# A change to a kernel

A Trainium2 kernel in Tile for eight cores. Each change is traced through the code before it is run; then its result is given, and at the end why.

## The inputs

From the reference program:

~~~python
kernel_name = 'mk_hybrid_d1_jaxref_r8_a8eea0'
~~~

The reference program's inputs, by name, type and shape, before any split over the cores:

~~~text
L0_attn_a_x: bfloat16 [1, 2048, 128]
L0_attn_a_Wq: bfloat16 [128, 128]
L0_attn_a_bq: bfloat16 [128]
L0_attn_a_Wk: bfloat16 [128, 8]
L0_attn_a_bk: bfloat16 [8]
L0_attn_a_Wv: bfloat16 [128, 8]
L0_attn_a_bv: bfloat16 [8]
L0_attn_a_Wo: bfloat16 [128, 128]
L0_attn_a_bo: bfloat16 [128]
L0_attn_b_W_toP: bfloat16 [128, 64]
L0_attn_b_W_U: bfloat16 [128, 64, 4]
L0_attn_b_W_F: bfloat16 [128, 64]
L0_attn_b_W_V: bfloat16 [64, 4]
L0_attn_b_W_lam: bfloat16 [64, 64]
L0_attn_b_B_mat: bfloat16 [64, 64]
L0_attn_b_C_mat: bfloat16 [64, 64]
L0_attn_b_W_fromP: bfloat16 [64, 128]
L0_ffn_sim_matrix: bfloat16 [128, 16]
L0_ffn_gates: bfloat16 [16]
L0_ffn_q_proj: bfloat16 [16, 128, 128]
L0_ffn_k_proj: bfloat16 [16, 128, 128]
L0_ffn_v_proj: bfloat16 [16, 128, 128]
L0_ffn_o_proj: bfloat16 [16, 128, 128]
~~~

## The kernel

This version passes the check below. Parts that the changes do not touch are left out, as marked.

~~~python
import numpy as np
import ml_dtypes
import concourse.bass as bass
import concourse.tile as tile
from concourse import mybir
from concourse.kernels.custom_comms.mesh import tile_mesh_allgather_device
F32 = mybir.dt.float32
F32R = mybir.dt.float32r
F16 = mybir.dt.float16
BF = mybir.dt.bfloat16
ALU = mybir.AluOpType
ACTF = mybir.ActivationFunctionType
AX = mybir.AxisListType
GROUPS = [list(range(8))]
T, D, NB = 2048, 128, 16
E = 16
def input_shard_spec():
    return {}
def _tables():
# ... lines 20 to 36 left out
    tri64 = (k % 64 <= q).astype(np.float32)
# ... lines 38 to 50 left out
def bc(ap, shape):
    return ap.to_broadcast(list(shape))
def exact(tc, I, out, tabs):
    nc = tc.nc
    V, S, PE, SP = nc.vector, nc.scalar, nc.tensor, nc.sync
    cf_d, csz_d, mk_d = tabs
    from contextlib import ExitStack
    with ExitStack() as es:
        cp = es.enter_context(tc.sbuf_pool(name="x_const", bufs=1))
        wk = es.enter_context(tc.sbuf_pool(name="x_work", bufs=1))
# ... lines 61 to 77 left out
        SP.dma_start(out=tri[:], in_=mk_d[:, 0, 7, :])
        V.tensor_copy(out=trf[:], in_=tri[:])
# ... lines 80 to 82 left out
        V.tensor_scalar(out=band[:, 15, :], in0=ops[:, 0:128], scalar1=0.5, scalar2=-3.0e38, op0=ALU.is_lt, op1=ALU.mult)
# ... lines 84 to 87 left out
        V.tensor_reduce(out=ind[:], in_=idf[:].rearrange("p (h d) -> p h d", d=8), axis=AX.X, op=ALU.add)
        def sqrt_inv(o, v, bias, scale=1.0):
# ... lines 90 to 108 left out
        def softmax_av(qT, KT, Vv, width, scale, b):
            for j in range(4):
                PE.matmul(ops[:, j * 512:(j + 1) * 512], lhsT=qT, rhs=KT[:, j * 512:(j + 1) * 512], start=True, stop=True)
            P = wk.tile([128, NB, 128], F32, name="x_P")
# ... lines 113 to 134 left out
        def mm(lhsT, rhs, n, rows=128):
# ... lines 136 to 138 left out
        with ExitStack() as st:
# ... lines 140 to 169 left out
            with tc.For_i(0, NB, 1) as b:
                qb = wk.tile([128, 128], F32, name="x_qb")
                V.tensor_copy(out=qb[:].unsqueeze(1), in_=Qa[:, bass.ds(b, 1), :])
                qT = tr(qb[:], "x_qT")
                ob = wk.tile([128, 128], F32, name="x_oa")
                with tc.For_i(0, 16, 1) as h:
                    qh = wk.tile([128, 128], F32, name="x_qh")
                    V.tensor_scalar(out=qh[:], in0=qT[:], scalar1=ind[:, bass.ds(h, 1)], scalar2=None, op0=ALU.mult)
                    o = softmax_av(qh[:], KTa, Va, 8, float(1.0 / np.sqrt(8.0)), b)
                    V.tensor_copy(out=ob[:, bass.ds(h * 8, 8)], in_=o[:, 0:8])
                oT = tr(ob[:], "x_oT")
                y = wk.tile([128, 128], F32, name="x_y")
                V.tensor_tensor(out=y[:], in0=mm(oT[:], W[:, 144:272], 128), in1=bi[:, 144:272], op=ALU.add)
                V.tensor_tensor(out=X[:, bass.ds(b, 1), :], in0=X[:, bass.ds(b, 1), :], in1=y[:].unsqueeze(1), op=ALU.add)
        def ffn():
            with ExitStack() as st:
                fp = st.enter_context(tc.sbuf_pool(name="x_ffn", bufs=1))
                Wf = {}
                for nm in "qkvo":
                    Wf[nm] = fp.tile([128, E, 128], F32, name="x_W" + nm)
                    b_ = wk.tile([128, E, 128], BF, name="xb_p", tag="xb", bufs=2)
                    SP.dma_start(out=b_[:], in_=I["ffn_%s_proj" % nm][:, :, :].rearrange("e c h -> c e h"))
                    V.tensor_copy(out=Wf[nm][:], in_=b_[:])
                simb = fp.tile([128, E], BF, name="x_simb")
                gb = fp.tile([128, E], BF, name="x_gb")
                SP.dma_start(out=simb[:], in_=I["ffn_sim_matrix"][:, :])
                SP.dma_start(out=gb[:], in_=bc(I["ffn_gates"][:].unsqueeze(0), (128, E)))
                simf = fp.tile([128, E], F32, name="x_simf")
                sq = fp.tile([128, E], F32, name="x_sq")
                sg = fp.tile([128, E], F32, name="x_sg")
                ones = fp.tile([128, 128], F32, name="x_ones")
                V.memset(ones[:], 1.0)
                V.tensor_copy(out=simf[:], in_=simb[:])
                V.tensor_tensor(out=sq[:], in0=simf[:], in1=simf[:], op=ALU.mult)
                sqrt_inv(sq[:], mm(ones[:], sq[:], E), c[:, 1:2])
                V.tensor_tensor(out=simf[:], in0=simf[:], in1=sq[:], op=ALU.mult)
                S.activation(out=sg[:], in_=gb[:], func=ACTF.Exp, scale=-1.0)
                V.tensor_scalar(out=sg[:], in0=sg[:], scalar1=1.0, scalar2=None, op0=ALU.add)
# ... lines 208 to 211 left out
                RWf = fp.tile([128, NB, E], F32, name="x_RWf")
                with tc.For_i(0, NB, 1) as b:
# ... lines 214 to 217 left out
                    V.tensor_reduce(out=ri[:, 0:1], in_=xq[:], axis=AX.X, op=ALU.add)
                    sqrt_inv(ri[:, 0:1], ri[:, 0:1], c[:, 1:2])
                    lg = wk.tile([128, E], F32, name="x_lg")
                    V.scalar_tensor_tensor(out=lg[:], in0=mm(xnT[:], simf[:], E), scalar=ri[:, 0:1], in1=sg[:], op0=ALU.mult, op1=ALU.subtract)
# ... lines 222 to 226 left out
                    ex = wk.tile([128, E], F32, name="x_ex")
                    S.activation(out=ex[:], in_=lg[:], func=ACTF.Exp, bias=ri[:, 1:2])
                    tm = wk.tile([128, E], F32, name="x_tm")
# ... lines 230 to 232 left out
                    rw = wk.tile([128, E], F32, name="x_rw")
                    V.scalar_tensor_tensor(out=rw[:], in0=tm[:], scalar=ri[:, 2:3], in1=ex[:], op0=ALU.mult, op1=ALU.add, accum_out=ri[:, 3:4])
                    V.reciprocal(out=ri[:, 3:4], in_=ri[:, 3:4])
                    V.tensor_scalar(out=rw[:], in0=rw[:], scalar1=ri[:, 3:4], scalar2=None, op0=ALU.mult)
                    V.tensor_copy(out=RWf[:, bass.ds(b, 1), :], in_=rw[:].unsqueeze(1))
                    acc = wk.tile([128, 3, 128], F32, name="x_acc")
                    V.memset(acc[:], 0.0)
                    for e in range(E):
                        p = pp.tile([128, 512], F32, name="x_p3", tag="W")
                        for i, nm in enumerate("qkv"):
                            PE.matmul(p[:, i * 128:(i + 1) * 128], lhsT=xnT[:], rhs=Wf[nm][:, e, :], start=True, stop=True)
                        V.scalar_tensor_tensor(out=acc[:].rearrange("p a b -> p (a b)"), in0=p[:, 0:384], scalar=rw[:, e:e + 1],
                                               in1=acc[:].rearrange("p a b -> p (a b)"), op0=ALU.mult, op1=ALU.add)
                    for i, dst in ((0, QTf), (1, KTf)):
                        t = tr(acc[:, i, :], "x_tqk%d" % i)
                        V.tensor_copy(out=dst[:, bass.ds(b * 128, 128)], in_=t[:])
                    V.tensor_copy(out=Vf[:, bass.ds(b, 1), :], in_=acc[:, 2:3, :])
                with tc.For_i(0, NB, 1) as b:
                    qT = wk.tile([128, 128], F32, name="x_qT2")
                    V.tensor_copy(out=qT[:], in_=QTf[:, bass.ds(b * 128, 128)])
                    o = softmax_av(qT[:], KTf, Vf, 128, float(1.0 / np.sqrt(128.0)), b)
                    oT = tr(o[:], "x_oT2")
                    rw = wk.tile([128, 1, E], F32, name="x_rw2")
                    V.tensor_copy(out=rw[:], in_=RWf[:, bass.ds(b, 1), :])
                    y = wk.tile([128, 128], F32, name="x_y2")
                    V.tensor_copy(out=y[:].unsqueeze(1), in_=X[:, bass.ds(b, 1), :])
                    for e in range(E):
                        V.scalar_tensor_tensor(out=y[:], in0=mm(oT[:], Wf["o"][:, e, :], 128), scalar=rw[:, 0, e:e + 1], in1=y[:],
                                               op0=ALU.mult, op1=ALU.add)
                    V.tensor_copy(out=X[:, bass.ds(b, 1), :], in_=y[:].unsqueeze(1))
        ffn()
        with ExitStack() as st:
            sp_ = st.enter_context(tc.sbuf_pool(name="x_ssm", bufs=1))
            def ld(src, shape, name):
                t = sp_.tile(list(shape), F32, name="x_" + name)
                b_ = wk.tile(list(shape), BF, name="xb_" + name, tag="xb", bufs=2)
                SP.dma_start(out=b_[:], in_=src)
                V.tensor_copy(out=t[:], in_=b_[:])
                return t
            Wt = ld(I["attn_b_W_toP"][:, :], (128, 64), "toP")
            WF = ld(I["attn_b_W_F"][:, :], (128, 64), "WF")
            U = ld(I["attn_b_W_U"][:, :, :].rearrange("d p a -> d (p a)"), (128, 256), "U")
            Vv = ld(bc(I["attn_b_W_V"][:, :].flatten().unsqueeze(0), (128, 256)), (128, 256), "WV")
            lamW = ld(I["attn_b_W_lam"][:, :], (64, 64), "lamW")
            Bm = ld(I["attn_b_B_mat"][:, :], (64, 64), "Bm")
            Cm = ld(I["attn_b_C_mat"][:, :], (64, 64), "Cm")
            fP = ld(I["attn_b_W_fromP"][:, :], (64, 128), "fP")
            V.tensor_tensor(out=U[:], in0=U[:], in1=Vv[:], op=ALU.mult)
            us = sp_.tile([128, 64], F32, name="x_us")
            V.tensor_reduce(out=us[:], in_=U[:].rearrange("d (p a) -> d p a", a=4), axis=AX.X, op=ALU.add)
            V.tensor_tensor(out=Wt[:], in0=Wt[:], in1=us[:], op=ALU.add)
            car = sp_.tile([64, 1], F32, name="x_car")
            V.memset(car[:], 0.0)
            def sigm(src, name):
                g = wk.tile([64, 128], F32, name=name)
                V.tensor_scalar(out=g[:], in0=src, scalar1=-80.0, scalar2=None, op0=ALU.max)
                S.activation(out=g[:], in_=g[:], func=ACTF.Exp, scale=-1.0)
                V.tensor_scalar(out=g[:], in0=g[:], scalar1=1.0, scalar2=None, op0=ALU.add)
                V.reciprocal(out=g[:], in_=g[:])
                return g
            with tc.For_i(0, NB, 1) as b:
# ... lines 294 to 299 left out
                V.tensor_tensor_scan(out=s[:], data0=lam[:], data1=mm(Bm[:], t[:], 128, 64), initial=car[:], op0=ALU.mult, op1=ALU.add)
                V.tensor_copy(out=car[:], in_=s[:, 127:128])
                V.tensor_tensor(out=t[:], in0=mm(Cm[:], s[:], 128, 64), in1=t[:], op=ALU.add)
                y = wk.tile([128, 128], F32, name="x_y3")
                V.tensor_tensor(out=y[:], in0=mm(t[:], fP[:], 128), in1=xb[:], op=ALU.add)
                V.tensor_copy(out=X[:, bass.ds(b, 1), :], in_=y[:].unsqueeze(1))
        ffn()
        Xb = cp.tile([128, NB, 128], BF, name="x_Xb")
        V.tensor_copy(out=Xb[:], in_=X[:])
        SP.dma_start(out=out[0, :, :].rearrange("(b p) c -> p b c", p=128), in_=Xb[:])
def kernel(tc, ins, outs):
    nc = tc.nc
    V, S, G, PE, SP = nc.vector, nc.scalar, nc.gpsimd, nc.tensor, nc.sync
    out = outs[0]
    I = {k.replace("L0_", ""): v for k, v in ins.items()}
# ... lines 315 to 320 left out
    gp = tc.sbuf_pool(name="good", bufs=1)
# ... lines 322 to 324 left out
    with es:
        cp = es.enter_context(tc.sbuf_pool(name="const", bufs=1))
        wk = es.enter_context(tc.sbuf_pool(name="work", bufs=2))
        one = es.enter_context(tc.sbuf_pool(name="one", bufs=1))
        msA = es.enter_context(ExitStack())
        msA.enter_context(tc.manual_schedule(engines={mybir.EngineType.SP, mybir.EngineType.DVE, mybir.EngineType.PE, mybir.EngineType.Activation, mybir.EngineType.Pool}))
        xsrc = I["attn_a_x"][0, :, :].rearrange("(b p) c -> p b c", p=128)
# ... lines 332 to 335 left out
        bia = cp.tile([128, 356], BF, name="bia")
        csz = cp.tile([128, 24, 8], F32, name="csz")
        identf_t = cp.tile([128, 128], F32, name="identf")
        S.preload_act_table_set("natural_log_exp_and_others")
        S.dma_start(out=cb[:], in_=cb_d[:, :])
        S.dma_start(out=Wraw[:, 20:148], in_=I["attn_a_Wq"][:, :])
        S.dma_start(out=Wraw[:, 0:8], in_=I["attn_a_Wk"][:, :])
        for i in range(4):
            (SP if i < 3 else S).dma_start(out=x_sb[:, 4 * i:4 * i + 4, :], in_=xsrc[:, 4 * i:4 * i + 4, :])
        SP.dma_start(out=Wraw[:, 12:20], in_=I["attn_a_Wv"][:, :])
        for nm, a, b in (("attn_a_bk", 0, 8), ("attn_a_bv", 12, 20), ("attn_a_bq", 20, 148)):
# ... lines 347 to 352 stand in the diff
        for k in range(2):
            SP.dma_start(out=xo[:, k:k + 1, :], in_=xsrc[:, bass.ds(offs[k], 1), :])
        identf = identf_t[:]
        cenf = cp.tile([128, 128], F32, name="cenf")
        ident = cb[:, 0:128]
# ... lines 358 to 364 stand in the diff
        W64 = cp.tile([64, 64 + 64 + 64 + 128], BF, name="W64")
        hot = cp.tile([128, 16], F32, name="hot")
        lamB = cp.tile([128, 128], BF, name="lamB")
        G.memset(lamB[:], 0.0)
        mask = cp.tile([128, 2, 8, 128], BF, name="mask")
        Wp = {}
        for nm in ("q", "k", "v", "o"):
            Wp[nm] = cp.tile([128, E, 128], BF, name="Wp_" + nm)
        def warmer(pool, tag="warm"):
            w = pool.tile([128, 512], F32, name="warm", tag=tag)
            def run(n):
                for _ in range(n):
                    PE.matmul(w[:], lhsT=ident, rhs=x_sb[:, 0:4, :].rearrange("p a b -> p (a b)"), start=True, stop=True)
            return run
        eps = cp.tile([128, 4], F32, name="eps")
        ones_b = cp.tile([128, 128], BF, name="ones_b")
        ones_f = cp.tile([128, 128], F32, name="ones_f")
        QTOK = cp.tile([128, 16, 64], BF, name="QTOK")
# ... lines 383 to 390 stand in the diff
        V.memset(eps[:, 3:4], 1.0)
        V.memset(ones_b[:], 1.0)
        V.memset(ones_f[:], 1.0)
        V.memset(KZ[:], 0.0)
        V.memset(QTOK[:, :, 48:64], 0.0)
# ... lines 396 to 409 stand in the diff
        for i in range(4):
            xT_ps = pO.tile([128, 1024], BF, name="xT_ps%d" % i, tag="o%d" % i)
            for j in range(4):
                PE.transpose(xT_ps[:, j * 128:(j + 1) * 128], x_sb[:, 4 * i + j, :], ident)
            if i == 2:
                S.copy(out=Wc[:], in_=Wc_ps[:, 0:212])
                S.copy(out=Wcf[:], in_=Wc_ps[:, 0:212])
                G.tensor_tensor(out=Wl[:], in0=Wcf[:], in1=Wc[:], op=ALU.subtract)
            S.copy(out=xT[:, 4 * i:4 * i + 4, :], in_=xT_ps[:, 0:512].rearrange("p (b c) -> p b c", c=128))
            if i == 1:
                pidP = nc.partition_id(engines=[ET.PE])
                wr3 = Wc_ps[:, 148:212].rearrange("p (h d) -> p h d", d=4)
                for dst, src in ((Wc_ps[:, 0:8], Wraw[:, 0:8]), (Wc_ps[:, 8:10], Wraw[:, 2:4]), (Wc_ps[:, 10:12], Wraw[:, 0:2]),
                                 (Wc_ps[:, 12:148], Wraw[:, 12:148]), (wr3[:, :, 0:2], wq3[:, :, 2:4]), (wr3[:, :, 2:4], wq3[:, :, 0:2])):
# ... lines 424 to 428 left out
        rz = cp.tile([128, 24], F32, name="rz")
        V.tensor_tensor(out=d1[:], in0=st[:, :, 1], in1=st[:, :, 4], op=ALU.subtract)
        V.tensor_tensor(out=d2[:], in0=st[:, :, 2], in1=st[:, :, 5], op=ALU.add)
        V.scalar_tensor_tensor(out=d1[:], in0=d1[:], scalar=32.0, in1=d1[:], op0=ALU.mult, op1=ALU.mult)
        V.tensor_tensor(out=d2[:], in0=d2[:], in1=d1[:], op=ALU.add)
# ... lines 434 to 440 stand in the diff
            for z in zs:
                b = 7 - z if z < 8 else z - 8
                PE.matmul(kv3[:, z, 0:20], lhsT=xT[:, b, :], rhs=W[:, 0:20], start=(z == 8 and W is Wc), stop=(W is Wl), skip_group_check=True)
        xTo = cp.tile([128, 2, 128], BF, name="xTo")
        for k in range(2):
            V.tensor_copy(out=xTo[:, k:k + 1, :], in_=xT[:, bass.ds(offs[k], 1), :])
        rso = cp.tile([128, 2], F32, name="rso")
        cso = cp.tile([128, 2, 8], F32, name="cso")
        bq3 = bia[:, 20:148].rearrange("p (h d) -> p h d", d=8)
        br3 = bia[:, 148:212].rearrange("p (h d) -> p h d", d=4)
        for dst, src in ((bia[:, 8:10], bia[:, 2:4]), (bia[:, 10:12], bia[:, 0:2]),
                         (br3[:, :, 0:2], bq3[:, :, 2:4]), (br3[:, :, 2:4], bq3[:, :, 0:2])):
            G.tensor_copy(out=dst, in_=src)
        q_ps = pO.tile([128, 512], F32, name="q_ps", tag="o1")
        for k in range(2):
            PE.matmul(q_ps[:, k * 192:(k + 1) * 192], lhsT=xTo[:, k, :], rhs=Wc[:, 20:212], start=True, stop=False)
# ... lines 457 to 466 stand in the diff
        qt = cp.tile([128, 2, 2, 16, 4], F32, name="qt")
        kr = cp.tile([128, 24, 2, 4], F32, name="kr")
        Vw = cp.tile([128, 17, 34], F32R, name="Vw")
        Vd = cp.tile([128, 2, 34], F32R, name="Vd")
        q0 = qn[:, :, 0:128].rearrange("p k (h d) -> p k h d", d=8)
        qr0 = qn[:, :, 128:192].rearrange("p k (h d) -> p k h d", d=4)
        def qsb(k):
# ... lines 474 to 486 stand in the diff
            V.tensor_copy(out=KZ[:, a:b, c:c + 16].rearrange("p s (r d) -> p s r d", d=8),
                          in_=bc(kv[:, a:b, 0:8].unsqueeze(2), (128, b - a, 2, 8)))
        for a, b, c in zr:
            V.tensor_tensor(out=KZ[:, a:b, c + 16:c + 24], in0=kv[:, a:b, 0:8], in1=KZ[:, a:b, c:c + 8], op=ALU.subtract)
        V.tensor_tensor(out=q0[:, :, :, 0:4], in0=qt[:, 0], in1=qt[:, 1], op=ALU.add)
        for k in range(2):
# ... lines 493 to 503 stand in the diff
        G.tensor_copy(out=Vw[:], in_=VZ[:, bass.ds(7 - pid, 17), :])
# ... lines 505 to 530 stand in the diff
        SP.dma_start(out=WtF[:, 64:128], in_=I["attn_b_W_F"][:, :])
        for k in range(2):
            SP.dma_start(out=lamB[64 * k:64 * k + 64, 64 * k:64 * k + 64], in_=I["attn_b_W_lam"][:, :])
        for k in range(2):
            SP.dma_start(out=hot[64 * k:64 * k + 64, :], in_=bc(cf_d[bass.ds(offs[k], 1), 0:16], (64, 16)))
        SP.dma_start(out=W64[:, 64:128], in_=I["attn_b_B_mat"][:, :])
        SP.dma_start(out=W64[:, 128:192], in_=I["attn_b_C_mat"][:, :])
        SP.dma_start(out=W64[:, 192:320], in_=I["attn_b_W_fromP"][:, :])
        SP.dma_start(out=Wo[:], in_=I["attn_a_Wo"][:, :])
# ... lines 540 to 573 stand in the diff
        WuF = cp.tile([128, 128], F32, name="WuF")
        Wtf = cp.tile([128, 128], F32, name="Wtf")
        WCF = cp.tile([128, 128], F32, name="WCF")
        lamF = cp.tile([128, 128], F32, name="lamF")
        sel = cp.tile([128, 2, 64], F32, name="sel")
        WT = cp.tile([64, 192], F32, name="WT")
        Wof = cp.tile([128, 128], F32, name="Wof")
        xob = cp.tile([128, 2, 128], F32, name="xob")
        identh_t = cp.tile([128, 128], F16, name="identh")
        identh = identh_t[:]
        big = cp.tile([128, 2, 8], F32, name="big")
        G.memset(big[:], 3.0e38)
        rwT = cp.tile([128, 256], BF, name="rwT")
        G.memset(rwT[:], 0.0)
# ... lines 588 to 616 stand in the diff
                V.tensor_copy(out=W64f[:, 64:320], in_=W64[:, 64:320])
                V.tensor_copy(out=lamF[:], in_=lamB[:])
                V.tensor_copy(out=WuF[:, 64:128], in_=WtF[:, 64:128])
# ... lines 620 to 634 stand in the diff
            (S.copy if c % 2 else V.tensor_copy)(out=oS[:, c * 512:(c + 1) * 512], in_=O_t[c][0:34, :])
        LA = cp.tile([128, 34], F32, name="LA")
        lA = LA[:, 0:32].rearrange("p (h k) -> p h k", k=2)
        rl = cp.tile([128, 16, 2], F32, name="rl")
        oM = cp.tile([128, 16, 2, 8], F32, name="oM")
        oN = cp.tile([128, 2, 16, 8], F32, name="oN")
# ... lines 641 to 648 stand in the diff
            hs = slice(8 * i, 8 * i + 8)
            V.reciprocal(out=rl[:, hs], in_=ot4[:, :, :, 16])
# ... lines 651 to 657 stand in the diff
            PE.transpose(oT_ps[:, 0:128], oN[:, k].rearrange("p a b -> p (a b)"), identf)
            S.copy(out=oT[:, k * 128:(k + 1) * 128], in_=oT_ps[:, 0:128])
# ... lines 660 to 666 stand in the diff
        msA.close()
        psA.close()
        ENG = {mybir.EngineType.DVE, mybir.EngineType.PE, mybir.EngineType.Activation}
        def stats(xin, l2):
            s6 = wk.tile([128, 2, 6], F32, name="s6")
# ... lines 672 to 679 left out
            if l2:
                lnw = wk.tile([128, 2], F32, name="lnw")
                riv = wk.tile([128, 2], F32, name="riv")
                S.activation(out=lnw[:], in_=mv[:, :, 1], func=ACTF.Ln, scale=128.0, bias=eps[:, 2:3])
            S.activation(out=lnv[:], in_=mv[:, :, 1], func=ACTF.Ln, bias=eps[:, 0:1])
            if l2:
                S.activation(out=riv[:], in_=lnw[:], func=ACTF.Exp, scale=-0.5)
            S.activation(out=rs[:], in_=lnv[:], func=ACTF.Exp, scale=-0.5)
            return rs, riv, mv
        def ffn(xin, xout, L, M, li, after=None):
            st_ = ExitStack()
            with st_:
                st_.enter_context(tc.manual_schedule(engines=ENG))
                pp = st_.enter_context(tc.psum_pool(name="ffn_ps%d" % li, bufs=1, reuse_waits="tile"))
                warm_up = warmer(pp)
                xrT = wk.tile([128, 256], F32, name="xrT")
                for k in range(2):
                    sl = slice(k * 128, (k + 1) * 128)
                    xr_ps = pp.tile([128, 512], F32, name="xr_ps%d" % k, tag="b%d" % k)
                    PE.transpose(xr_ps[:, 0:128], xin[:, k, :], identf)
                    S.copy(out=xrT[:, sl], in_=xr_ps[:, 0:128])
                warm_up(1)
                lg_ps = pp.tile([128, 512], F32, name="lg_ps", tag="b2")
                for k in range(2):
                    PE.matmul(lg_ps[:, k * 16:(k + 1) * 16], lhsT=xrT[:, k * 128:(k + 1) * 128], rhs=simc[:], start=True, stop=True)
                if li == 1:
                    wt_ps = pp.tile([128, 512], F32, name="wt_ps", tag="rb", bufs=4)
                    PE.transpose(wt_ps[0:64, 0:128], Weff[:], identf)
                    PE.transpose(wt_ps[0:64, 128:192], W64f[:, 128:192], identf[0:64, 0:64])
                warm_up(2 if li == 1 else 6)
                rs, riv, mv = stats(xin, True)
                if li == 1:
                    S.copy(out=WT[:], in_=wt_ps[0:64, 0:192])
                    wf_ps = pp.tile([128, 512], F32, name="wf_ps", tag="rb", bufs=4)
# ... lines 714 to 717 left out
                    warm_up(3)
# ... lines 719 to 729 left out
                for k in range(2):
                    S.activation(out=ex[:, k, :], in_=lg[:, k, :], func=ACTF.Exp, bias=npm[:, k:k + 1])
                if li == 1:
                    S.copy(out=WuF[:, 0:64], in_=wf_ps[:, 0:64])
                    S.copy(out=Wtf[:], in_=wf_ps[:, 64:192])
                    S.copy(out=WCF[:], in_=wf_ps[:, 192:320])
# ... lines 736 to 746 left out
                for k in range(2):
                    V.scalar_tensor_tensor(out=val[:, k, :], in0=tm[:, k, :], scalar=ia[:, k:k + 1], in1=pe_[:, k, :],
                                           op0=ALU.mult, op1=ALU.add, accum_out=sm[:, k:k + 1])
                V.reciprocal(out=sm[:], in_=sm[:])
                rw = wk.tile([128, 2, 16], BF, name="rw")
                V.tensor_tensor(out=rw[:], in0=val[:], in1=bc(sm[:].unsqueeze(2), (128, 2, 16)), op=ALU.mult)
                rt_ps = pp.tile([128, 1024], BF, name="rt_ps", tag="b0")
                for k in range(2):
                    PE.transpose(rt_ps[0:16, k * 128:(k + 1) * 128], rw[:, k, :], ident)
# ... lines 756 to 759 left out
                for k in range(2):
                    G.tensor_scalar(out=xn[:, k, :], in0=xin[:, k, :], scalar1=mv[:, k, 0:1], scalar2=rs[:, k:k + 1], op0=ALU.subtract, op1=ALU.mult)
                for k in range(2):
                    PE.transpose(xt_ps[:, k * 128:(k + 1) * 128], xn[:, k, :], identh)
                S.copy(out=xtb[:], in_=xt_ps[:, 0:256])
                RW = wk.tile([128, E, 256], F16, name="RW", bufs=1)
                xs = wk.tile([128, E, 256], F16, name="xs", bufs=1)
# ... lines 767 to 772 left out
                Kall = wk.tile([128, 8, 256], F16, name="Kall", bufs=1)
                Vall = wk.tile([128, 8, 2, 128], F16, name="Vall", bufs=1)
                rbs = {}
                def spread(g):
                    rb = pp.tile([128, 512], F32, name="rb", tag="rb", bufs=4)
                    for j in range(2):
                        PE.matmul(rb[:, j * 256:(j + 1) * 256], lhsT=bc(ident[:, 2 * g + j:2 * g + j + 1], (128, 128)), rhs=rwT[:],
                                  start=True, stop=True)
                    rbs[g] = rb[:].rearrange("p (a b) -> p a b", b=256)
                def keep(g):
                    S.copy(out=RW[:, 2 * g:2 * g + 2, :], in_=rbs[g])
                def scale(g, direct=False, eng=V):
                    gs = slice(2 * g, 2 * g + 2)
                    eng.tensor_tensor(out=xs[:, gs, :], in0=rbs[g] if direct else RW[:, gs, :],
                                      in1=bc(xtb[:].unsqueeze(1), (128, 2, 256)), op=ALU.mult)
                done = []
                def kproj(g):
                    for e in (2 * g, 2 * g + 1):
                        PE.matmul(k_ps[:, 0:256], lhsT=Wp["k"][:, e, :], rhs=xs[:, e, :], start=not done, stop=len(done) == 15)
                        done.append(e)
# ... lines 793 to 796 left out
                scale(0)
                scale(1, eng=G)
                scale(3, True)
                scale(2)
# ... lines 801 to 807 left out
                scale(6, True)
                scale(7, True)
                scale(4)
                scale(5)
                for g in (3, 2, 1, 6, 7, 4, 5):
                    kproj(g)
                S.copy(out=kst[:], in_=k_ps[:, 0:256])
                tile_mesh_allgather_device(tc, Kall[:], kst[:], "R p f -> S p R f", replica_groups=GROUPS, stream="k")
                for e in range(E):
                    for k in range(2):
                        PE.matmul(v_ps[:, k * 128:(k + 1) * 128], lhsT=xs[:, e, k * 128:(k + 1) * 128], rhs=Wp["v"][:, e, :],
                                  start=(e == 0 and k == 0), stop=(e == E - 1), skip_group_check=True)
                V.tensor_copy(out=vst[:], in_=v_ps[:, 0:256].rearrange("p (a b) -> p a b", b=128))
                for g in (6, 7):
                    S.copy(out=RW[:, 2 * g:2 * g + 2, :], in_=rbs[g])
                tile_mesh_allgather_device(tc, Vall[:], vst[:], "R p b f -> S p R b f", replica_groups=GROUPS, stream="v")
                for e in range(E):
                    PE.matmul(q_ps[:, 0:256], lhsT=Wp["q"][:, e, :], rhs=xs[:, e, :], start=(e == 0), stop=(e == E - 1))
                S.copy(out=qst[:], in_=q_ps[:, 0:256])
            st_ = ExitStack()
            with st_:
                st_.enter_context(tc.manual_schedule(engines=ENG))
                pp = st_.enter_context(tc.psum_pool(name="ffa_ps%d" % li, bufs=1, reuse_waits="tile"))
                PA = wk.tile([128, 8, 256], BF, name="PA", bufs=1)
                PB = wk.tile([128, 8, 128], BF, name="PB", bufs=1)
# ... lines 833 to 897 left out
        with st_:
            st_.enter_context(tc.manual_schedule(engines=ENG))
            pp = st_.enter_context(tc.psum_pool(name="ssm_ps", bufs=1, reuse_waits="tile"))
            rs, _, mv = stats(x2, False)
            xn = wk.tile([128, 2, 128], F32, name="xnb")
            warm_up = warmer(pp)
# ... lines 904 to 981 left out
        SP.dma_start(out=ov[:, 0:8, :], in_=fin[:, :, 0, :])
        S.dma_start(out=ov[:, 8:16, :], in_=hi)
        with tc.psum_pool(name="cnt_ps", bufs=1) as pp:
# ... lines 985 to 993 left out
~~~

## The check

Each version is built for the chip and then run in the instruction-level simulator with its race detector on. The run must end, and the outputs must be finite and agree with the reference within bounds. A version can fail by a data race, a semaphore race, a deadlock, NaN or inf, wrong values, a read of memory that it has not written, or a refusal by the build. The simulator fills memory that was never written with NaN and refuses most reads of bytes that still belong to an earlier tile. Tile gives a tile its slot at its first write; tiles of one tag take their slots in the order in which the code first writes them, while other ready work may be reordered; a deadlock over slots is found when the kernel is built.

## Change 1, to the kernel above

~~~diff
--- before.py
+++ after.py
@@ -347,6 +347,8 @@
             SP.dma_start(out=bia[:, a:b], in_=bc(I[nm][:].unsqueeze(0), (128, b - a)))
         SP.dma_start(out=csz[:], in_=csz_d[:, :, :])
         SP.dma_start(out=identf_t[:], in_=cf_d[:, :])
+        sim = cp.tile([128, E], BF, name="sim")
+        SP.dma_start(out=sim[:], in_=I["ffn_sim_matrix"][:, :])
         ET = mybir.EngineType
         pid = nc.partition_id(engines=[ET.SP, ET.DVE, ET.Pool])
         offs = (pid, 15 - pid)
@@ -358,7 +360,6 @@
         cen = cb[:, 128:256]
         tri64 = cb[:, 256:384]
         Wo = cp.tile([128, 128], BF, name="Wo")
-        sim = cp.tile([128, E], BF, name="sim")
         WU = cp.tile([128, 64, 4], BF, name="WU")
         WV = cp.tile([128, 256], BF, name="WV")
         WtF = cp.tile([128, 128], BF, name="WtF")
@@ -383,8 +384,8 @@
         KZ = cp.tile([128, 25, 64], BF, name="KZ")
         VZ = cp.tile([128, 24, 34], F32R, name="VZ")
         KT = cp.tile([128, 9, 128], BF, name="KT")
-        QT = cp.tile([128, 2048], BF, name="QT")
-        QT2 = cp.tile([128, 2048], BF, name="QT2")
+        KT2 = cp.tile([128, 9, 128], BF, name="KT2")
+        QT = cp.tile([128, 1024], BF, name="QT")
         V.memset(eps[:, 0:1], 1e-5)
         V.memset(eps[:, 1:2], 1e-12)
         V.memset(eps[:, 2:3], 1e-17)
@@ -396,14 +397,13 @@
         G.memset(VZ[:].bitcast(F32), 0.0)
         G.tensor_copy(out=VZ[:, 0:8, 16:17], in_=bc(ones_f[:, 0:1].unsqueeze(1), (128, 8, 1)))
         G.tensor_copy(out=VZ[:, 8:24, 33:34], in_=bc(ones_f[:, 0:1].unsqueeze(1), (128, 16, 1)))
-        G.memset(QT[64:128], 0.0)
         wq3 = Wraw[:, 20:148].rearrange("p (h d) -> p h d", d=8)
         psA = es.enter_context(ExitStack())
-        pS = psA.enter_context(tc.psum_pool(name="pS", bufs=3))
+        pS = psA.enter_context(tc.psum_pool(name="pS", bufs=2))
         pO = psA.enter_context(tc.psum_pool(name="pO", bufs=1))
         xT = cp.tile([128, NB, 128], BF, name="xT")
         st = cp.tile([128, NB, 6], F32, name="st")
-        Wc_ps = pS.tile([128, 512], F32, name="Wc_ps", tag="S")
+        Wc_ps = pS.tile([128, 1024], F32, name="Wc_ps", tag="S")
         Wc = cp.tile([128, 212], BF, name="Wc")
         Wl = cp.tile([128, 212], BF, name="Wl")
         Wcf = cp.tile([128, 212], F32, name="Wcf")
@@ -434,7 +434,7 @@
         S.activation(out=d1[:], in_=d2[:], func=ACTF.Ln, scale=1.0 / 128.0, bias=eps[:, 0:1])
         S.activation(out=rz[:, 8:24], in_=d1[:], func=ACTF.Exp, scale=-0.5)
         S.activation(out=rz[:, 0:8], in_=rev(d1[:, 0:8]), func=ACTF.Exp, scale=-0.5)
-        kv_ps = pS.tile([128, 512], F32, name="kv_ps", tag="S")
+        kv_ps = pS.tile([128, 1024], F32, name="kv_ps", tag="S")
         kv3 = kv_ps[:, 0:480].rearrange("p (b c) -> p b c", c=20)
         first = list(range(8, 20)) + list(range(8))
         for zs, W in ((first, Wc), (first, Wl), (range(20, 24), Wc), (range(20, 24), Wl)):
@@ -457,10 +457,18 @@
             PE.matmul(q_ps[:, k * 192:(k + 1) * 192], lhsT=xTo[:, k, :], rhs=Wl[:, 20:212], start=False, stop=True)
         for k in range(2):
             G.tensor_copy(out=cso[:, k:k + 1, :], in_=csz[:, bass.ds(offs[k] + 8, 1), :])
+        simf = cp.tile([128, E], F32, name="simf")
+        sim2 = cp.tile([128, E], F32, name="sim2")
+        simn = cp.tile([128, E], F32, name="simn")
+        simc = cp.tile([128, E], F32, name="simc")
+        G.tensor_copy(out=simf[:], in_=sim[:])
+        G.tensor_tensor(out=sim2[:], in0=simf[:], in1=simf[:], op=ALU.mult)
         for k in range(2):
             G.tensor_copy(out=rso[:, k:k + 1], in_=rz[:, bass.ds(offs[k] + 8, 1)])
         warm_up = warmer(pO, "o2")
-        warm_up(6)
+        ss_ps = pO.tile([128, 512], F32, name="ss_ps", tag="o3")
+        PE.matmul(ss_ps[:, 0:E], lhsT=ones_f[:], rhs=sim2[:], start=True, stop=True)
+        warm_up(7)
         kv = cp.tile([128, 24, 12], F32, name="kv")
         vz = cp.tile([128, 24, 8], F32, name="vz")
         qn = cp.tile([128, 2, 192], F32, name="qn")
@@ -474,13 +482,15 @@
             V.scalar_tensor_tensor(out=qn[:, k, :], in0=q_ps[:, k * 192:(k + 1) * 192], scalar=rso[:, k:k + 1], in1=bia[:, 20:212], op0=ALU.mult, op1=ALU.add)
         V.tensor_tensor(out=kv[:], in0=kv3[:, :, 0:12], in1=bc(rz[:].unsqueeze(2), (128, 24, 12)), op=ALU.mult)
         S.copy(out=vz[:], in_=kv3[:, :, 12:20])
+        S.activation(out=sim2[:], in_=ss_ps[:, 0:E], func=ACTF.Ln, bias=eps[:, 1:2])
+        S.activation(out=sim2[:], in_=sim2[:], func=ACTF.Exp, scale=-0.5)
+        V.tensor_tensor(out=kv[:], in0=kv[:], in1=bc(bia[:, 0:12].unsqueeze(1), (128, 24, 12)), op=ALU.add)
         qsb(0)
-        V.tensor_tensor(out=kv[:], in0=kv[:], in1=bc(bia[:, 0:12].unsqueeze(1), (128, 24, 12)), op=ALU.add)
-        qsb(1)
         V.tensor_tensor(out=kr[:, :, 0, :], in0=kv[:, :, 0:4], in1=csz[:, :, 0:4], op=ALU.mult)
         V.tensor_tensor(out=kr[:, :, 1, :], in0=kv[:, :, 8:12], in1=csz[:, :, 4:8], op=ALU.mult)
+        qsb(1)
+        V.tensor_tensor(out=kv[:, :, 0:4], in0=kr[:, :, 0, :], in1=kr[:, :, 1, :], op=ALU.add)
         V.tensor_tensor(out=qt[:, 0], in0=q0[:, :, :, 0:4], in1=bc(cso[:, :, 0:4].unsqueeze(2), (128, 2, 16, 4)), op=ALU.mult)
-        V.tensor_tensor(out=kv[:, :, 0:4], in0=kr[:, :, 0, :], in1=kr[:, :, 1, :], op=ALU.add)
         V.tensor_tensor(out=qt[:, 1], in0=qr0, in1=bc(cso[:, :, 4:8].unsqueeze(2), (128, 2, 16, 4)), op=ALU.mult)
         zr = ((0, 8, 0), (8, 24, 24))
         for a, b, c in zr:
@@ -493,11 +503,14 @@
             c = 24 * k
             V.tensor_copy(out=QTOK[:, :, c:c + 8], in_=q0[:, k])
             S.copy(out=QTOK[:, :, c + 16:c + 24], in_=q0[:, k])
+        kx = cp.tile([64, 64], BF, name="kx")
         for k in range(2):
             c = 24 * k
             V.tensor_tensor(out=QTOK[:, :, c + 8:c + 16], in0=q0[:, k], in1=QTOK[:, :, c:c + 8], op=ALU.subtract)
         G.tensor_tensor(out=vz[:], in0=vz[:], in1=bc(rz[:].unsqueeze(2), (128, 24, 8)), op=ALU.mult)
         G.tensor_tensor(out=vz[:], in0=vz[:], in1=bc(bia[:, 12:20].unsqueeze(1), (128, 24, 8)), op=ALU.add)
+        G.tensor_tensor(out=simn[:], in0=simf[:], in1=sim2[:], op=ALU.mult)
+        G.tensor_scalar(out=cenf[:], in0=identf, scalar1=-1.0 / 128.0, scalar2=None, op0=ALU.add)
         for a, b, c in ((0, 8, 0), (8, 24, 17)):
             G.tensor_copy(out=VZ[:, a:b, c:c + 8], in_=vz[:, a:b, :])
             G.tensor_tensor(out=VZ[:, a:b, c + 8:c + 16], in0=vz[:, a:b, :], in1=VZ[:, a:b, c:c + 8].bitcast(F32), op=ALU.subtract)
@@ -505,26 +518,35 @@
         for h in range(2):
             G.tensor_copy(out=Vd[0:64, h, :], in_=Vw[64 * h:64 * h + 64, 0, :])
             G.tensor_copy(out=Vd[64:128, h, :], in_=Vw[64 * h:64 * h + 64, 16, :])
-        kt_ps = [pS.tile([128, 1024], BF, name="kt_ps%d" % i, tag="S") for i in range(2)]
-        kt9_ps = pO.tile([128, 1024], BF, name="kt9_ps", tag="m")
-        kt3 = [t[:, 0:512].rearrange("p (g c) -> p g c", c=128) for t in kt_ps]
+        PE.matmul(ss_ps[:, 64:64 + E], lhsT=cenf[:], rhs=simn[:], start=True, stop=True)
+        V.tensor_copy(out=simc[:], in_=ss_ps[:, 64:64 + E])
+        kt_ps = [pS.tile([128, 1024], F32, name="kt_ps%d" % i, tag="S") for i in range(2)]
+        kt3 = [t[:].bitcast(BF)[:, 0:640].rearrange("p (g c) -> p g c", c=128) for t in kt_ps]
         npid = pidP * (-1)
         for g in range(9):
-            PE.transpose(kt3[g // 4][:, g % 4, :] if g < 8 else kt9_ps[:, 0:128], KZ[:, bass.ds(npid + (7 + 2 * g), 2), :].rearrange("p a b -> p (a b)"), ident)
+            PE.transpose(kt3[0][:, g, :] if g < 4 else kt3[1][:, g - 4, :], KZ[:, bass.ds(npid + (7 + 2 * g), 2), :].rearrange("p a b -> p (a b)"), ident)
         S.copy(out=KT[:, 0:4, :], in_=kt3[0][:, 0:4, :])
-        S.copy(out=KT[:, 4:8, :], in_=kt3[1][:, 0:4, :])
-        warm_up(1)
+        S.copy(out=KT[:, 4:9, :], in_=kt3[1][:, 0:5, :])
         QT3 = QT[:].rearrange("p (n c) -> p n c", c=128)
-        for hf in range(2):
-            qt_ps = pO.tile([128, 1024], BF, name="qt_ps%d" % hf, tag="o%d" % (3 * hf))
-            qt3 = qt_ps[:].rearrange("p (g c) -> p g c", c=128)
-            for g in range(4):
-                PE.transpose(qt3[:, g, :], QTOK[:, 2 * (4 * hf + g):2 * (4 * hf + g) + 2, :].rearrange("p a b -> p (a b)"), ident)
-            for i in range(2):
-                (S.copy if (hf, i) == (1, 0) else V.tensor_copy)(out=QT3[0:64, 8 * i + 4 * hf:8 * i + 4 * hf + 4, :], in_=qt3[64 * i:64 * i + 64, 0:4, :])
+        for c in range(2):
+            qt_ps = pO.tile([128, 1024], BF, name="qt_ps%d" % c, tag="o%d" % c)
+            qt3 = qt_ps[:, 0:512].rearrange("p (g c) -> p g c", c=128)
+            for j in range(4):
+                h = 2 * (4 * c + j)
+                PE.transpose(qt3[:, j, :], QTOK[:, h:h + 2, :].rearrange("p a b -> p (a b)"), ident)
+            V.tensor_copy(out=QT3[:, 4 * c:4 * c + 4, :], in_=qt3[:, 0:4, :])
+        kt2_ps = pO.tile([128, 1024], BF, name="kt2_ps", tag="o3")
+        kt23 = kt2_ps[:].rearrange("p (g c) -> p g c", c=128)
+        for g in range(1, 9):
+            PE.transpose(kt23[:, g - 1, :], KZ[:, bass.ds(npid + (6 + 2 * g), 2), :].rearrange("p a b -> p (a b)"), ident)
+        V.tensor_copy(out=kx[:], in_=KT[0:64, 0, 64:128])
+        V.tensor_copy(out=KT[0:64, 0, 64:128], in_=KT[0:64, 8, 0:64])
+        V.tensor_copy(out=KT[0:64, 8, 0:64], in_=kx[:])
+        V.tensor_copy(out=KT[64:128, 8, :], in_=KT[0:64, 8, :])
+        V.tensor_copy(out=KT2[:, 1:9, :], in_=kt23[:])
+        V.tensor_copy(out=KT2[64:128, 8, :], in_=KT[0:64, 0, :])
         for nm, a, b in (("attn_a_bo", 212, 340), ("ffn_gates", 340, 356)):
             SP.dma_start(out=bia[:, a:b], in_=bc(I[nm][:].unsqueeze(0), (128, b - a)))
-        SP.dma_start(out=sim[:], in_=I["ffn_sim_matrix"][:, :])
         SP.dma_start(out=WU[:], in_=I["attn_b_W_U"][:, :, :])
         SP.dma_start(out=WV[:], in_=bc(I["attn_b_W_V"][:, :].flatten().unsqueeze(0), (128, 256)))
         SP.dma_start(out=WtF[:, 0:64], in_=I["attn_b_W_toP"][:, :])
@@ -540,34 +562,27 @@
         for nm in ("k", "v", "q", "o"):
             SP.dma_start(out=Wp[nm][:], in_=I["ffn_%s_proj" % nm][:, :, :].rearrange("e c h -> c e h"))
         SP.dma_start(out=mask[:], in_=mk_d[:, :, bass.ds(7 - pid, 8), :])
-        V.tensor_copy(out=KT[0:64, 0, 64:128], in_=kt9_ps[0:64, 0:64])
-        V.tensor_copy(out=KT[0:64, 8, 0:64], in_=kt3[0][0:64, 0, 64:128])
-        V.tensor_copy(out=KT[0:64, 8, 64:128], in_=kt9_ps[0:64, 64:128])
-        V.tensor_copy(out=KT[64:128, 8, :], in_=kt9_ps[64:128, 0:128])
         scA = float(1.0 / np.sqrt(np.float32(8.0)))
         O_t = [pO.tile([128, 512], F32, name="O%d" % c, tag="o%d" % c) for c in range(4)]
-        order = [2, 4, 0, 6, 8, 10, 16, 12, 14] + list(range(1, 16, 2))
+        units = [(0, g, c) for g in (1, 2, 0, 3, 4, 5, 6, 7) for c in range(2)] + [(0, 8, 0)] + [(1, g, c) for g in (8, 1, 2, 3, 4, 5, 6, 7) for c in range(2)]
         pend = []
         navs = [0] * 4
         def flush(n):
             while len(pend) > n:
-                P, sl_, c = pend.pop(0)
-                if sl_ == 16:
-                    P3 = P[:].rearrange("p (a b) -> p a b", b=64)
-                    for d in range(2):
-                        cc = 2 * c + d
-                        navs[cc] += 1
-                        PE.matmul(O_t[cc][0:34, :].rearrange("p (a b) -> p a b", b=128)[:, :, 64:128], lhsT=Vd[:, 1, :], rhs=P3[:, 4 * d:4 * d + 4, :],
-                                  start=False, stop=navs[cc] == 17, skip_group_check=True)
-                    continue
-                navs[c] += 1
-                PE.matmul(O_t[c][0:34, :], lhsT=Vw[:, sl_, :] if sl_ else Vd[:, 0, :], rhs=P[:], start=navs[c] == 1, stop=navs[c] == 17,
-                          skip_group_check=True)
+                P, t, g, c = pend.pop(0)
+                for i in range(2):
+                    if (t, g) == (0, 8):
+                        for cc in range(2):
+                            navs[2 * i + cc] += 1
+                            PE.matmul(O_t[2 * i + cc][0:34, :].rearrange("p (a b) -> p a b", b=128)[:, :, 64:128], lhsT=Vd[:, 1, :],
+                                      rhs=P[:, i, :].rearrange("p (a b) -> p a b", b=64)[:, 4 * cc:4 * cc + 4, :],
+                                      start=False, stop=navs[2 * i + cc] == 17, skip_group_check=True)
+                        continue
+                    cc, sl_ = 2 * i + c, 2 * g + i - t
+                    navs[cc] += 1
+                    PE.matmul(O_t[cc][0:34, :], lhsT=Vw[:, sl_, :] if sl_ % 16 else Vd[:, 0, :], rhs=P[:, i, :],
+                              start=navs[cc] == 1, stop=navs[cc] == 17, skip_group_check=True)
         sg = cp.tile([128, E], F32, name="sg")
-        simf = cp.tile([128, E], F32, name="simf")
-        sim2 = cp.tile([128, E], F32, name="sim2")
-        simn = cp.tile([128, E], F32, name="simn")
-        simc = cp.tile([128, E], F32, name="simc")
         Y = cp.tile([128, 64, 4], F32, name="Y")
         Weff = cp.tile([128, 64], F32, name="Weff")
         W64f = cp.tile([64, 320], F32, name="W64f")
@@ -588,29 +603,26 @@
         zz = cp.tile([128, 128], F32, name="zz")
         G.memset(zz[:], 0.0)
         G.tensor_copy(out=sel[:], in_=bc(identf[:, 0:64].unsqueeze(1), (128, 2, 64)))
-        G.tensor_scalar(out=cenf[:], in0=identf, scalar1=-1.0 / 128.0, scalar2=None, op0=ALU.add)
-        for idx, s in enumerate(order):
-            for c in (0, 1) if s == 16 else (0, 1, 2, 3) if s == 15 else (0, 2, 1, 3):
-                s_ps = pS.tile([128, 512], F32, name="s_ps", tag="S")
-                PE.matmul(s_ps[:], lhsT=KT[:, s // 2, :],
-                          rhs=(QT2 if s % 2 else QT)[:, c * 512:(c + 1) * 512] if s != 16 else QT3[:, 8 * c:8 * c + 8, 64:128], start=True, stop=True)
-                P = wk.tile([128, 512], F32R, name="P", bufs=10)
-                S.activation(out=P[:], in_=s_ps[:], func=ACTF.Exp, scale=scA)
-                if s in (0, 16):
-                    w = 64 if s else 128
-                    V.tensor_tensor(out=P[:].rearrange("p (a b) -> p a b", b=w), in0=P[:].bitcast(F32).rearrange("p (a b) -> p a b", b=w),
-                                    in1=bc(tri64[:, 0:w].unsqueeze(1), (128, 512 // w, w)), op=ALU.mult)
-                pend.append((P, s, c))
-                flush(4 if idx in (0, 1, 2, 3, 6) else 3)
-            if idx == 3:
-                V.memset(QT2[0:64, :], 0.0)
-                V.tensor_copy(out=QT2[64:128, :], in_=QT[0:64, :])
-            if idx == 4:
+        for idx, (t, g, c) in enumerate(units):
+            s_ps = pS.tile([128, 1024], F32, name="s_ps", tag="S")
+            for i in range(2):
+                rows = slice(64 * i, 64 * i + 64)
+                PE.matmul(s_ps[:, 512 * i:512 * i + 512], lhsT=(KT2 if t else KT)[rows, g, :],
+                          rhs=QT3[rows, 0:8, 64:128] if (t, g) == (0, 8) else QT[rows, c * 512:(c + 1) * 512], start=True, stop=True)
+            P = wk.tile([128, 2, 512], F32R, name="P", bufs=6)
+            S.activation(out=P[:].rearrange("p a b -> p (a b)"), in_=s_ps[:], func=ACTF.Exp, scale=scA)
+            if g in (0, 8):
+                w = 128 if (t, g) != (0, 8) else 64
+                Pm = P[:, t:t + 1, :] if w == 128 else P[:]
+                Pm = Pm.rearrange("p i (a b) -> p (i a) b", b=w)
+                n = 4 if w == 128 else 16
+                V.tensor_tensor(out=Pm, in0=Pm.bitcast(F32), in1=bc(tri64[:, 0:w].unsqueeze(1), (128, n, w)), op=ALU.mult)
+            pend.append((P, t, g, c))
+            flush(2)
+            if idx == 12:
                 S.activation(out=sg[:], in_=bia[:, 340:356], func=ACTF.Exp, scale=-1.0)
                 V.tensor_scalar(out=sg[:], in0=sg[:], scalar1=1.0, scalar2=None, op0=ALU.add)
                 V.reciprocal(out=sg[:], in_=sg[:])
-                V.tensor_copy(out=simf[:], in_=sim[:])
-                V.tensor_tensor(out=sim2[:], in0=simf[:], in1=simf[:], op=ALU.mult)
                 V.tensor_tensor(out=Y[:], in0=WU[:], in1=WV[:].rearrange("p (a b) -> p a b", b=4), op=ALU.mult)
                 V.tensor_reduce(out=Weff[:], in_=Y[:], axis=AX.X, op=ALU.add)
                 V.tensor_tensor(out=Weff[:], in0=Weff[:], in1=WtF[:, 0:64], op=ALU.add)
@@ -620,15 +632,6 @@
                 V.tensor_copy(out=Wof[:], in_=Wo[:])
                 V.tensor_tensor(out=xob[:], in0=xo[:], in1=bc(bia[:, 212:340].unsqueeze(1), (128, 2, 128)), op=ALU.add)
                 V.tensor_copy(out=identh, in_=ident)
-            if idx == 8:
-                ss_ps = pO.tile([128, 512], F32, name="ss_ps", tag="m")
-                PE.matmul(ss_ps[:, 0:E], lhsT=ones_f[:], rhs=sim2[:], start=True, stop=True)
-                S.activation(out=sim2[:], in_=ss_ps[:, 0:E], func=ACTF.Ln, bias=eps[:, 1:2])
-                S.activation(out=sim2[:], in_=sim2[:], func=ACTF.Exp, scale=-0.5)
-                G.tensor_tensor(out=simn[:], in0=simf[:], in1=sim2[:], op=ALU.mult)
-            if idx == 10:
-                PE.matmul(ss_ps[:, 64:64 + E], lhsT=cenf[:], rhs=simn[:], start=True, stop=True)
-                V.tensor_copy(out=simc[:], in_=ss_ps[:, 64:64 + E])
         flush(0)
         oS = cp.tile([34, 2048], F32, name="oS")
         for c in range(4):
@@ -641,8 +644,8 @@
         oT = cp.tile([128, 256], F32, name="oT")
         oN5 = oN[:].rearrange("p k (g i) d -> p i g k d", i=2)
         for i in range(2):
-            ot_ps = pS.tile([128, 512], F32, name="ot_ps", tag="S")
-            ot3 = ot_ps[:].rearrange("p (h c) -> p h c", c=64)
+            ot_ps = pS.tile([128, 1024], F32, name="ot_ps", tag="S")
+            ot3 = ot_ps[:, 0:512].rearrange("p (h c) -> p h c", c=64)
             for g in range(8):
                 PE.transpose(ot3[:, g, 0:34], oS[:, (8 * i + g) * 128:(8 * i + g + 1) * 128], identf[0:34, 0:34])
             ot4 = ot3[:, :, 0:34].rearrange("p h (k c) -> p h k c", k=2)
@@ -651,7 +654,7 @@
             V.tensor_reduce(out=oM[:, hs], in_=ot4[:, :, :, 0:16].rearrange("p h k (c d) -> p h k d c", c=2), axis=AX.X, op=ALU.add)
             V.tensor_tensor(out=oN5[:, i], in0=oM[:, hs], in1=bc(rl[:, hs].unsqueeze(3), (128, 8, 2, 8)), op=ALU.mult)
             S.copy(out=lA[:, hs], in_=ot4[:, :, :, 16])
-        warm_up = warmer(pO, "m")
+        warm_up = warmer(pO, "o2")
         warm_up(4)
         for k in range(2):
             oT_ps = pO.tile([128, 512], F32, name="oT_ps%d" % k, tag="o%d" % k)
@@ -660,7 +663,7 @@
         warm_up(1)
         x1 = cp.tile([128, 2, 128], F32, name="x1")
         for k in range(2):
-            pr_ps = pO.tile([128, 512], F32, name="pr_ps%d" % k, tag="o%d" % (2 + k))
+            pr_ps = pO.tile([128, 512], F32, name="pr_ps%d" % k, tag="o%d" % k)
             PE.matmul(pr_ps[:, 0:128], lhsT=oT[:, k * 128:(k + 1) * 128], rhs=Wof[:], start=True, stop=True)
             V.tensor_tensor(out=x1[:, k, :], in0=pr_ps[:, 0:128], in1=xob[:, k, :], op=ALU.add)
         warm_up(2)
~~~

### Trace

1. The hunks in order:
 - `sim` and its load move ahead of `nc.partition_id`.
 - `QT2` goes, `KT2` comes, and `QT` shrinks to `[128, 1024]`.
 - The `G.memset(QT[64:128], 0.0)` goes. `pS` has `bufs=2`, and its tiles become `[128, 1024]` F32.
 - The `sim` norm chain moves up, with `ss_ps` in tag `o3`. The `qsb` calls are reordered.
 - `kx` is added, `simn` and `cenf` move up on G, and the K and Q transposes are rewritten.
 - `units` replaces `order`, and scores run as 64-row pairs. `P` is `[128, 2, 512]`, 6 bufs.
 - The tail moves from tags `m`, `o2`, `o3` to `o2`, `o0`, `o1`.

2. PSUM space. A `pS` tile is 1024 × 4 = 4096 B, two banks, so two slots take four banks. Tags `o0` to `o3` take four more, giving eight of eight. Every printed use of `m` (`kt9_ps`, `ss_ps`, the second warmer) is gone. The sum is exactly full and fits.

3. Does any slot wait on a later instruction?
 - Tag `S` runs `Wc_ps`, `kv_ps`, `kt_ps0`, `kt_ps1`, then `s_ps`. `kv_ps` was last read by the `kv` product and `S.copy(out=vz[:]...)`, both earlier; `kt_ps` is read by two S copies before the score loop.
 - `o3` runs `xT_ps3`, `ss_ps`, `kt2_ps`, `O3`. The `simc` copy stands before the `kt2` transposes, and the `KT2` copy before `O3`.
 - `o1` runs `xT_ps1`, `q_ps`, `qt_ps1`, `O1`; both `qsb` calls come first.
 - `o2` holds the warm tile until `O2`; the removed `warm_up(1)` was its later use.
 - In the tail, `pr_ps0` takes `o0` after `S.copy(out=oT...)` of `oT_ps0`.
 Every release lies earlier in code order, so no cycle forms.

4. The norm chain by name: `sim` by DMA, then `simf`, `sim2` on G, `ss_ps[:, 0:E]` on PE, Ln and Exp on S into `sim2`, `simn` on G, PE with `cenf`, then `simc`. `ones_f` and `eps[:, 1:2]` are memset earlier, and `cenf` is written on G before the PE use. G touches only SBUF here. Could the second `start=True` at columns 64:80 harm columns 0:16? It clears bits, not data, and S has already consumed those columns, since `simn` depends on `sim2`. `simc` keeps its name for `ffn`.

5. The `qsb` reordering. `kr` reads `kv[:, :, 0:4]` and `kv[:, :, 8:12]` after the bias add; `kv[:, :, 0:4]` is overwritten only after both `kr` products. `qt` reads `q0` after `qsb(1)`. Values are unchanged.

6. K transposes. `t[:].bitcast(BF)[:, 0:640]` is 1280 B, inside the first bank. Groups g=0..3 go to `kt3[0]`, and g=4..8 go to `kt3[1]` indices 0..4; the copies read exactly 0:4 and 0:5. The input slot is 7 − pid + 2g; at pid 0, g=8 it covers 23 and 24, within 25. For `kt23`, 6 − pid + 2g runs from 1 (pid 7, g=1) to 22 and 23 (pid 0, g=8). Eight bf16 groups fill 2048 B, one bank. Runs are even and aligned, as the Trainium skill's PSUM page requires for 2-byte transposes.

7. Meaning of the halves. `KT` rows 0:64 hold local slot 2g and rows 64:128 slot 2g+1. `KT2` holds 2g−1 and 2g. `QT` rows 0:64 hold even heads, rows 64:128 odd heads; column group 4c+j is head pair 4c+j. Formerly, column block 8i + 4hf + j was head 2(4hf+j)+i, so old chunk 2i+c matches `cc = 2 * i + c`. All 128 rows of `QT` are now written, so the removed memset leaves no gap.

8. The half swaps. `kx` takes slot 0's second half; `KT[0:64, 0, 64:128]` takes slot 16's first half; `KT[0:64, 8, 0:64]` takes `kx`. This equals the old three copies. `KT[64:128, 8, :]` then duplicates rows 0:64, and `KT2[64:128, 8, :]` takes the fixed slot 0. That last copy follows the bulk `KT2[:, 1:9, :]` copy, so it survives. Is the unwritten `KT2[:, 0, :]` read? The t=1 units use g in 8, 1..7 only; no.

9. Units by hand.
 - First, (0,1,0): i=0 gives slot 2 into `O_t[0]`, i=1 slot 3 into `O_t[2]`, both starting. (0,1,1) starts 1 and 3.
 - (0,0,c): slot 0 uses `Vd[:, 0, :]`, and slot 1 uses `Vw`.
 - (0,8,0): the four `O_t` each receive columns 64:128 with `Vd[:, 1, :]`.
 - (1,8,c): i=0 is slot 15; i=1 is `sl_` 16, and 16 % 16 = 0 picks `Vd[:, 0, :]`, matching the slot 0 keys put in `KT2`.
 - Last, (1,7,1): slots 13 and 14.
 Even heads get slots 0,2..14 and 1..15; odd heads get 1..15, 2..14 and 0. Each bank counts 8 + 1 + 8 = 17, the constant in `stop`. Each `start` comes once, on a full-width write.

10. Masks. (0,0): `P[:, 0:1, :]`, the i=0 half, four groups of 128. (1,8): `P[:, 1:2, :]`, i=1. (0,8): all of `P`, 16 groups of 64; i and a merge because 8 × 64 = 512. These are exactly the slot 0 and slot 16 scores.

11. Row tiles. The TensorE page allows 64-row operands starting at 0 and 64. Do the two collide in PSUM? These two row tiles may not access one bank at the same time; here i=0 writes floats 0:512 and i=1 512:1024, separate 2 KiB banks. Reuse of a slot waits for the Exp read. The Exp reads two banks in one instruction, which the advanced-details page permits on trn2. Both operands of each matmul start on the same partition.

12. Buffers. `pend` holds three `P` at most before `flush(2)`, against 6 slots. SBUF changes by +4096 for `P`, −8192 + 2048 + 2304 for Q and `KT2`, +128 for `kx`: +384 B per partition. The total cannot be formed.

13. The block at `idx == 12` reads only loaded tensors, and `simf` and `sim2` are no longer needed there. V also performs the mask at index 16 afterwards; nothing earlier waits on this block.

14. Weighing. No fault was met. The riskiest access is the paired row-tiled score write into one `s_ps`; `s_ps[:, 512 * i:512 * i + 512]` closes it by giving each row tile its own bank. The F32 to BF `bitcast` is the least certain for the build, but its slice stays in range. The forecast is a pass.

Verdict before the run: it passes the check (chance of passing: 82 in 100).

### Result

The version passed the check.

## Why change 1 passed

A near version read memory that it had not written, or went out of bounds:

~~~text
concourse.bass_interp.WorkerFailure: Worker process crashed during simulation: 1 (exit code 1), 2 (exit code 1), 3 (exit code 1), 4 (exit code 1), 5 (exit code 1), 6 (exit code 1), 7 (exit code 1), 8 (exit code 1)
Worker 1 raised RuntimeError: Attempt to read data for sbuf tensor cenf_139 (id: 15) accessed memory that's uninitialized
(The other workers' errors are in this exception's `raised`, and on stderr.)
~~~

From that version to this one:

~~~diff
--- before.py
+++ after.py
@@ -504,6 +504,4 @@
             V.tensor_copy(out=QTOK[:, :, c:c + 8], in_=q0[:, k])
             S.copy(out=QTOK[:, :, c + 16:c + 24], in_=q0[:, k])
-        PE.matmul(ss_ps[:, 64:64 + E], lhsT=cenf[:], rhs=simn[:], start=True, stop=True)
-        V.tensor_copy(out=simc[:], in_=ss_ps[:, 64:64 + E])
         kx = cp.tile([64, 64], BF, name="kx")
         for k in range(2):
@@ -521,4 +519,6 @@
             G.tensor_copy(out=Vd[0:64, h, :], in_=Vw[64 * h:64 * h + 64, 0, :])
             G.tensor_copy(out=Vd[64:128, h, :], in_=Vw[64 * h:64 * h + 64, 16, :])
+        PE.matmul(ss_ps[:, 64:64 + E], lhsT=cenf[:], rhs=simn[:], start=True, stop=True)
+        V.tensor_copy(out=simc[:], in_=ss_ps[:, 64:64 + E])
         kt_ps = [pS.tile([128, 1024], F32, name="kt_ps%d" % i, tag="S") for i in range(2)]
         kt3 = [t[:].bitcast(BF)[:, 0:640].rearrange("p (g c) -> p g c", c=128) for t in kt_ps]
~~~

The move could most easily have broken at the centring matmul. `PE.matmul(ss_ps[:, 64:64 + E], lhsT=cenf[:], rhs=simn[:], start=True, stop=True)` reads two tiles that change 1 also writes at a new place. The line that keeps it right is `G.tensor_scalar(out=cenf[:], in0=identf, scalar1=-1.0 / 128.0, scalar2=None, op0=ALU.add)`. It is the only printed write of `cenf`. With `G.tensor_tensor(out=simn[:], in0=simf[:], in1=sim2[:], op=ALU.mult)`, it stands before the matmul in code order.

In the near version the matmul and the `simc` copy stood above `kx = cp.tile([64, 64], BF, name="kx")`, so above both G writes. Dependencies are tracked from each instruction to earlier accesses of a tile. A read placed before the first write therefore has nothing to wait for, and the later write is at most ordered after it. The message names the pair's read side: "sbuf tensor cenf_139" was uninitialized. `simn` was equally unwritten there, though the printed message does not name it. The two-hunk move below `Vd` restores write before read.

The deciding rule, that a tile must be written in code order before a matmul reads it, comes from the code's order and the message.

The trace in hindsight. The forecast was right. Step 4 decided it: it lists `simn` on G, then "PE with `cenf`", and states that `cenf` "is written on G before the PE use", which is exactly what the near version lacked. Step 14 named the paired row-tiled score write as the riskiest access; the one worker error printed from the near run names only `cenf`. The pass settles three points for the build and simulator: the F32 to BF `bitcast` of step 14, the SBUF total that step 12 could not form (its +384 B recounts), and the full eight banks of step 2. Behaviour on a chip was not run.

To carry over. When a matmul and the writes of its operands are both moved earlier, check for each operand tile that its first write stands above the read in code order. Between accesses of one tile outside loops, the framework adds waits only on those already traced.
